# A change to a kernel

A Trainium2 kernel in raw Bass. Each change is traced through the code before it is run; then its result is given, and at the end why.

## The inputs

The reference program's inputs, by name, type and shape:

~~~text
L0_attn_hidden_states: float32 [8, 512, 256]
L0_attn_Wq: float32 [256, 384]
L0_attn_Wk: float32 [256, 384]
L0_attn_Wv: float32 [256, 384]
L0_attn_Wa: float32 [256, 6]
L0_attn_Wb: float32 [256, 6]
L0_attn_Wg: float32 [256, 384]
L0_attn_Wo: float32 [384, 256]
L0_attn_conv_q: float32 [384, 4]
L0_attn_conv_k: float32 [384, 4]
L0_attn_conv_v: float32 [384, 4]
L0_attn_rms_w: float32 [64]
L0_ffn_centroids: float32 [16, 256]
L0_ffn_gate_bias: float32 [16]
L0_ffn_wg_s: float32 [256, 256]
L0_ffn_wu_s: float32 [256, 256]
L0_ffn_wd_s: float32 [256, 256]
L0_ffn_wg: float32 [16, 256, 128]
L0_ffn_wu: float32 [16, 256, 128]
L0_ffn_wd: float32 [16, 128, 256]
L1_attn_W_K: float32 [16, 128, 256]
L1_attn_W_Q: float32 [16, 128, 256]
L1_attn_W_V: float32 [16, 128, 256]
L1_attn_W_O: float32 [256, 2048]
L1_ffn_lut: float32 [16]
L1_ffn_gate_idx: int32 [688, 256]
L1_ffn_up_idx: int32 [688, 256]
L1_ffn_down_idx: int32 [256, 688]
~~~

## The kernel

This version passes the check below. Parts that the changes do not touch are left out, as marked.

~~~python
from contextlib import ExitStack
import math
import numpy as np
import concourse.bass as bass
from concourse import mybir
ALU = mybir.AluOpType
ACT = mybir.ActivationFunctionType
F32 = mybir.dt.float32
F32R = mybir.dt.float32r
BF16 = mybir.dt.bfloat16
I32 = mybir.dt.int32
AX_X = mybir.AxisListType.X
P = 128
NB, T, D = 8, 512, 256
NT = T // P
# ... lines 16 to 23 left out
NH, DH = 16, 128
# ... lines 25 to 58 left out
NG = NB * NH
# ... lines 60 to 67 left out
LN_PARTS = (1, 4, 8, 11, 14)
def two_layer_program(nc, x_in, w0, wab, cw, invf, rmsw, wo0, cent, gbias, wexp, iota16, tri, tileno, wpair, fidx, lut, out):
    ctx = ExitStack()
    with ctx:
# ... lines 72 to 77 left out
        x1 = nc.dram_tensor("x1_between_stages", [NB, T, D], F32, kind="Internal").ap()
        bank = [ctx.enter_context(nc.psum_tensor(f"bank{i}", [P, 512], F32)) for i in range(8)]
# ... lines 80 to 93 left out
        with ExitStack() as first_layer:
# ... lines 95 to 98 left out
            ge_even, go_even = (sa(name, [P, RT, T]) for name in ("ge0", "go0"))
            w8 = [sa(f"w8_{part}", [P, KD, 8, ROW], F32R) for part in ("high", "low")]
            ge_odd, go_odd = (sa(name, [P, RT, T]) for name in ("ge1", "go1"))
            ge, go = [ge_even, ge_odd], [go_even, go_odd]
            ve, vo, sn, cs, al, be = (sa(name, [P, RT, T]) for name in ("ve", "vo", "sn", "cs", "al", "be"))
            sq = [sa(f"sq{i}", [P, 2, T]) for i in range(2)]
            oe, oo = (sa(name, [P, 2, T]) for name in ("oe", "oo"))
            tt = sa("tt", [P, 4, T])
            ang = [sa(f"ang{i}", [P, T]) for i in range(2)]
            turns = [sa(f"turns{i}", [P, T]) for i in range(2)]
            hT2 = [sa(f"hT2_{part}", [P, 2, KD, T], F32R) for part in ("high", "low")]
# ... lines 110 to 113 left out
            hm = sa("hm", [P, 2, KD, T])
# ... lines 115 to 151 left out
        fa2 = [sb(f"fa2_{part}", [P, NM, T], F32R) for part in ("high", "low")]
        with ExitStack() as experts_pass:
# ... lines 154 to 163 left out
            sx("over_scratch", [P, 10 * T])
# ... lines 165 to 170 left out
        h2 = [split(f"h2{i}", [P, KD, T]) for i in range(2)]
        f2 = split("f2", [P, KD, T])
        yg = sb("yg", [P, NT, 2, D])
        q2 = split("q2", [P, T])
        k2 = split("k2", [P, T])
        v2 = [split(f"v2{i}", [P, NT, 2, DH]) for i in range(2)]
        pr = sb("pr", [P, NT, T])
        p2 = split("p2", [P, 3, T])
        q_first, k_first, p_last = (sb(name, [P, P]) for name in ("q_first", "k_first", "p_last"))
        v_last = [sb(f"v_last{i}", [P, 2, DH]) for i in range(2)]
        z2 = split("z2", [P, T])
# ... lines 182 to 184 left out
        fsg = [sb(f"fsg{i}", [P, T]) for i in range(2)]
        ft = [sb(f"ft{i}", [P, T]) for i in range(2)]
# ... lines 187 to 293 left out
        s_ql = sem("q_split")
        s_kh = sem("k_high")
        s_kl = sem("k_split")
        s_vh = sem("v_high")
        s_vl = sem("v_split")
        s_s = sem("scores_bank")
        s_msk = sem("score_masked_bank")
        s_mx = sem("score_max_bank")
        s_e = sem("exps")
        s_t = sem("probs_transposed_bank")
        s_ph = sem("probs_high_bank")
        s_pl = sem("probs_split_bank")
        s_z = sem("z_product")
        s_zh = sem("z_high")
        s_zl = sem("z_split")
        s_o = sem("out_product_bank")
        s_ob = sem("out_product_added")
        s_ri = sem("row_sum_inverted")
        s_fwh = sem("ffn_weights_high")
        s_fw = sem("ffn_weights_split")
        s_fg = sem("ffn_gate_product")
        s_fu = sem("ffn_up_product")
        s_fs = sem("ffn_silu")
        s_fm = sem("ffn_activation")
        s_fh = sem("ffn_activation_high")
        s_fa = sem("ffn_activation_split")
        s_fd = sem("ffn_down_bank")
        s_fadd = sem("ffn_down_added")
        CONST_DMAS, CONST2_DMAS = 4, 11
        block = ctx.enter_context(nc.Block())
        def stored(engine):
            for i in range(4):
                engine.wait_ge(s_yst[i], 16 * NTILE // 8)
        def first_layer_over(engine):
            engine.wait_ge(s_acc, 2 * NU)
            for i in range(2):
                engine.wait_ge(s_sc[i], 16 * 2 * UT * NU // 2)
        def rows(ap):
            return ap.rearrange("(n p) d -> p n d", p=P)
        def row_parts(r):
            if r == SPLIT_ROW:
                return ((slice(0, P), 1, slice(P // 2, ROW)), (slice(0, P // 2), 0, slice(P, ROW)))
            return ((slice(0, P), r // 2, slice(0, P)),)
        GATES = ((4, 0), (5, 0), (4, 1), (5, 1), (4, 2), (5, 2), (6, 0), (7, 0), (6, 1), (7, 1), (6, 2), (7, 2))
        SCORE_BANKS = ((0, 2), (1,), (3,))
        PROB_TILES = ((0,), (1, 3), (2,))
        PROB_COLS = (4 * P, 3 * P, 2 * P)
        LAST = NT - 1
        def score(i):
            if i == 0:
                return bank[2][:, 3 * P:4 * P]
            return bank[{2: 2, 1: 3, 3: 4}[i]][:, 0:(i + 1) * P]
        DIAGONALS = (bank[2][:, 2 * P:4 * P], bank[3][:, P:2 * P], bank[4][:, 3 * P:4 * P])
        def prob_at(j):
            return ((0, 0), (1, 0), (2, 0), (1, 3 * P))[j]
        @block.sync
        def _(sp):
            def load_unit(u):
                if u >= 3:
                    sp.wait_ge(s_x1s[u % 3], 32 * (u // 3))
                for ab in range(2):
                    sp.dma_start(xu[u % 3][ab][:], rows(x_in[2 * u + ab, :, :])).then_inc(s_x[u % 3], 16)
            load_unit(0)
            for dst, src in ((w8raw[:, :, 0:6, :], w0), (wabs[:], wab), (cws[:], cw), (invfs[:], invf)):
                sp.dma_start(dst, src).then_inc(s_const, 16)
            for dst, src in ((rmsws[:], rmsw), (wo_all[:], wo0[0:P]), (wo_rest[0:P // 2], wo0[P:ROW]),
                             (wo_rest[P // 2:P], wo0[P:ROW]), (cents[:], cent), (gbiass[:], gbias), (iotas[:], iota16),
                             (before32, tri), (tilenos[:], tileno), (luts[:], lut),
                             (wsh[:], wexp[NEXP:NE].rearrange("e p n -> p e n"))):
                sp.dma_start(dst, src).then_inc(s_const2, 16)
            for u in range(1, 3):
                load_unit(u)
            sp.wait_ge(s_setup, 1)
            sp.wait_ge(s_hl, 4)
            for n in range(NTILE // 8):
                sp.dma_start(xsort[n * 8 * P:(n + 1) * 8 * P, :].rearrange("(t p) d -> p t d", p=P),
                             zero[:].unsqueeze(1).to_broadcast([P, 8, D])).then_inc(s_zero, 16)
            def load_indices(c):
                if c >= 2:
                    sp.wait_ge(s_lidx, c - 1)
                sp.dma_start(fidxs[:, c, :], fidx[c, :, :]).then_inc(s_fidx[c % 2], 16)
            for u in range(NU):
                for ab in range(2):
                    sp.wait_ge(s_acc, 2 * u + ab + 1)
                    sp.dma_start(x1[2 * u + ab, :, :].rearrange("(n p) d -> p n d", p=P), xu[u % 3][ab][:]
                                 ).then_inc(s_x1s[u % 3], 16)
                if u + 3 < NU:
                    load_unit(u + 3)
                if u == NU - 2:
                    sp.wait_ge(s_pv, 12 * NU)
                    sp.wait_ge(s_pg, 12 * NU)
                    for c in range(EARLY_CHUNKS):
                        load_indices(c)
                    sp.wait_ge(s_gm, RT * NU)
                    sp.wait_ge(s_ms, RT * NU)
                    sp.dma_start(wres[:], wexp[0:NEXP].rearrange("e p n -> p e n")).then_inc(s_wres, 16)
            def pair_weights(p, w):
                return ((s_wr[p], wraw[p][:, 0:4 * D], w[:, 0:4 * D]),
                        (s_wrv[p], wraw[p][:, 4 * D:6 * D], w[:, 4 * D:6 * D]),
# ... lines 393 to 428 left out
        def _(pool):
# ... lines 430 to 512 left out
            for g in range(NG):
                if g + 1 < NG:
                    low_out_weights(g + 1, (g + 1) % 2, (g + 1) // 2 % 2)
                if g + 2 < NG:
                    low_qk_weights(g + 2, g % 2, (g + 2) // 2 % 2)
                n = g // 2 + 2
                if g % 2 and n < NG // 2:
# ... lines 520 to 527 left out
        def _(sc):
            sc.wait_ge(s_made2, 4)
            def high(dst, src, done, scale=1.0):
                sc.activation(dst, src, ACT.Copy, scale=scale).then_inc(done, 1)
            def unit_apply(u, which, src, dst, done, ready):
                sc.wait_ge(ready, u + 1)
                for ab in range(2):
# ... lines 535 to 538 left out
                    ins.then_inc(done, 1)
# ... lines 540 to 543 left out
            def tap_angle(u, r):
                sc.wait_ge(s_pv, 12 * u + 4 * r + 1)
                sc.activation(ang[(RT * u + r) % 2][:], bank[0][:], ACT.Copy,
                              scale=cws[:, r % 2, 0, TAPS - 1:TAPS]).then_inc(s_ft, 1)
            def tap_value(u, r):
                if u >= 1:
                    sc.wait_ge(s_scan, RT * (u - 1) + r + 1)
                for j, dst in enumerate((ve, vo)):
                    sc.wait_ge(s_pv, 12 * u + 4 * r + 3 + j)
                    sc.activation(dst[:, r, :], bank[2 + j][:], ACT.Copy,
                                  scale=cws[:, r % 2, 2 + j, TAPS - 1:TAPS]).then_inc(s_ft, 1)
            def whole_turns(u, r):
# ... lines 556 to 559 left out
                sc.activation(turns[n % 2][:], ang[n % 2][:], ACT.Copy, scale=1.0 / TWO_PI, bias=ROUND
                              ).then_inc(s_n1, 1)
                sc.wait_ge(s_n1, n + 1)
                sc.activation(turns[n % 2][:], turns[n % 2][:], ACT.Copy, bias=-ROUND).then_inc(s_n, 1)
# ... lines 564 to 572 left out
            def gates(u, places):
# ... lines 574 to 585 left out
                for p in places:
                    quant, r = GATES[p]
                    if quant >= 6:
                        dst = (al, be)[quant - 6][:, r, :]
                        sc.wait_ge(s_gr, 12 * u + p + 1)
                        sc.activation(dst, dst, ACT.Copy, scale=0.5, bias=0.5).then_inc(s_ab, 1)
# ... lines 592 to 598 left out
            def spread_rms(u):
                sc.wait_ge(s_rr, u + 1)
                sc.activation(rexp[:], ry48[:].unsqueeze(2).to_broadcast([P, NT * RT * 4, PAIRS]), ACT.Copy
# ... lines 602 to 606 left out
            def router_input(u):
                for j in range(4):
                    sc.wait_ge(s_t2, 4 * u + j + 1)
                    sc.activation(hm[:, j // KD, j % KD, :], bank[(6, 7, 4, 5)[j]][:], ACT.Copy).then_inc(s_hm, 1)
# ... lines 611 to 670 left out
                if y + 1 < NU:
                    unit_apply(y + 1, 0, xu[(y + 1) % 3], xn1, s_xn1, s_ln1)
                for n in range(4):
                    shared_silu(x, n)
                if y + 1 < NU:
                    input_high(y + 1)
            x = NU - 1
            for r in range(RT):
                squares(x, r)
            spread_rms(x)
            router_norm(x)
            router_input(x)
            router_exp(x)
            for n in range(4):
                shared_silu(x, n)
            def tile_input(t):
                sc.wait_ge(s_et, t + 1)
                if t >= 2:
                    sc.wait_ge(s_eg, t - 1)
                sc.activation(xT[t % 2][:].rearrange("p k n -> p (k n)"), bank[t % 2][:, 0:D], ACT.Copy
                              ).then_inc(s_ex2, 1)
            def tile_silu(t):
                sc.wait_ge(s_eg, t + 1)
                if t >= 2:
                    sc.wait_ge(s_ea, t - 1)
                sc.activation(esg[t % 2][:], bank[2 + t % 2][:, 0:P], ACT.Silu).then_inc(s_es, 1)
            def tile_turned(t):
                sc.wait_ge(s_eu, t + 1)
                if t >= 2:
                    sc.wait_ge(s_ed, t - 1)
                sc.activation(ehT[t % 2][:], bank[4 + t % 2][:, 0:P], ACT.Copy).then_inc(s_ec, 1)
            def tile_result(t):
                n = t // 2
                sc.wait_ge(s_ed, t + 1)
                if t % 2 == 0 and n >= 4:
                    sc.wait_ge(s_yst[n % 4], 16 * (n // 4))
                sc.activation(ey[n % 4][:, t % 2, :], bank[6 + t % 2][:, 0:D], ACT.Copy).then_inc(s_ey, 1)
            def store_tiles(n):
                sc.wait_ge(s_ey, 2 * n + 2)
                sc.dma_start(ysort[2 * n * P:2 * (n + 1) * P, :].rearrange("(t p) d -> p t d", p=P), ey[n % 4][:]
                             ).then_inc(s_yst[n % 4], 16)
            def layer_norm_high(n, b, dst, bank0):
# ... lines 713 to 722 stand in the diff
            def high_v(c, src):
                sc.wait_ge(s_v, c + 1 + 3 * START)
                n = 2 - c % 2
                if c % 2:
                    sc.activation(v_last[c // 2 % 2][:].rearrange("p h n -> p (h n)"), src[:, D:2 * D], ACT.Copy)
                high(v2[c // 2 % 2][0][:, 2 * (c % 2):2 * (c % 2) + n].rearrange("p t h n -> p (t h n)"),
                     src[:, 0:n * D], s_vh)
            def high_qk_weights(g):
                e, r = g % 2, g // 2 % 2
                sc.wait_ge(s_wr[r], 16 * (g // 4 + 1))
                if g >= 2:
                    sc.wait_ge(s_k, g - 1 + 2 * START)
                high(wqk2[e][0][:].rearrange("p c k n -> p (c k n)"), wraw[r][:, 2 * e * D:2 * (e + 1) * D], s_wqh)
            def high_v_weights(n):
                r = n % 2
                sc.wait_ge(s_wrv[r], 16 * (n // 2 + 1))
                if n >= 2:
                    sc.wait_ge(s_v, 2 * n - 2 + 3 * START)
                high(wv2[r][0][:].rearrange("p k n -> p (k n)"), wraw[r][:, 4 * D:6 * D], s_wvh)
            def high_out_weights(g):
                e, r = g % 2, g // 2 % 2
                sc.wait_ge(s_wro[r], 16 * (g // 4 + 1))
                if g >= 2:
                    sc.wait_ge(s_o, 2 * g - 2 + 3 * START)
                high(wo2[e][0][:], wraw_o[r][:, e, :], s_woh)
            def high_ffn_weights(n):
                if n == 0:
                    sc.wait_ge(s_lut, NB * LUTN)
                high(fw2[0][:, n * FC:(n + 1) * FC], fws[:, n * FC:(n + 1) * FC], s_fwh)
            for t in range(NTILE + 4):
                if t < NTILE:
                    tile_input(t)
                if t >= 5 and t % 2 == 1:
                    store_tiles((t - 5) // 2)
                if 0 <= t - 1 < NTILE:
                    tile_silu(t - 1)
                if 0 <= t - 2 < NTILE:
                    tile_turned(t - 2)
                if 0 <= t - 3 < NTILE:
                    tile_result(t - 3)
                if t == 40:
                    high_qk_weights(0)
                    high_qk_weights(1)
                    high_v_weights(0)
                    high_v_weights(1)
                    high_out_weights(0)
            def softmax(g):
                for n, tiles in enumerate(SCORE_BANKS):
                    sc.wait_ge(s_mx, 3 * g + n + 1)
                    for i in tiles:
                        ins = sc.activation(pr[:, i, 0:(i + 1) * P], score(i), ACT.Exp, scale=-1.0, bias=negmax[:, i:i + 1],
                                            accum_out=rsum[:, i:i + 1])
                ins.then_inc(s_e, 1)
# ... lines 776 to 783 stand in the diff
                high(z2[0][:], bank[0][:], s_zh)
            def silu(b, m):
                sc.wait_ge(s_fg, b * NM + m + 1)
                if b * NM + m >= 2:
                    sc.wait_ge(s_fm, b * NM + m - 1)
                used = slice(0, P if m < NFULL else P // 2)
                sc.activation(fsg[m % 2][used, :], bank[6][used, :], ACT.Silu).then_inc(s_fs, 1)
            def high_unit(b, m):
                sc.wait_ge(s_fm, b * NM + m + 1)
                if m == 0 and b >= 1:
                    sc.wait_ge(s_fd, 2 * b)
                used = slice(0, P if m < NFULL else P // 2)
                high(fa2[0][used, m, :], ft[m % 2][used, :], s_fh)
            def store_out(b):
                sc.wait_ge(s_fadd, 2 * b + 2)
                sc.dma_start(rows(out[b, :, :]), xs[b % 3][:]).then_inc(s_st2[b % 3], 16)
            def head(g):
# ... lines 801 to 813 stand in the diff
                if b > 0 and 0 <= h - H_UNIT < NM:
                    silu(b - 1, h - H_UNIT)
                if b + 1 < NB and h == H_TURN2:
                    layer_norm_high(2, b + 1, h2[(b + 1) % 2], 6)
                if g % 2 and g // 2 + 2 < NG // 2:
                    high_v_weights(g // 2 + 2)
                if g < FFN_PARTS:
                    high_ffn_weights(g)
                high_z(g)
                if b > 0 and h == H_STORE:
# ... lines 824 to 830 stand in the diff
                head(g)
            last = NB - 1
            layer_norm_high(3, last, f2, 6)
            silu(last, 0)
            for m in range(NM):
                if m + 1 < NM:
                    silu(last, m + 1)
                high_unit(last, m)
            store_out(last)
            for i in range(3):
                sc.wait_ge(s_st2[i], 16 * len(range(i, NB, 3)))
        @block.vector
        def _(v):
            v.sem_inc(s_ob, START)
            for state in (fill[0], ntile[0], newest, free_tile, expert_of, zero):
                v.memset(state[:], 0.0)
            v.memset(one16[:], 1.0)
            v.memset(all_bf[:], 1.0).then_inc(s_setup, 1)
            linked = [0]
            def link(ins):
                linked[0] += 1
                ins.then_inc(s_l0, 1)
                v.wait_ge(s_l0, linked[0])
            def rsqrt_seed(y_, a_, n, link):
                link(v.tensor_scalar(y_[:, 0:n].bitcast(I32), a_[:, 0:n].bitcast(I32), -0.5, RSQRT_SEED,
                                     ALU.mult, ALU.add))
            def rsqrt_step(y_, t_, a_, n, link):
                link(v.tensor_tensor(t_[:, 0:n], y_[:, 0:n], y_[:, 0:n], ALU.mult))
                link(v.scalar_tensor_tensor(t_[:, 0:n], t_[:, 0:n], -0.5, a_[:, 0:n], ALU.mult, ALU.mult))
                link(v.scalar_tensor_tensor(y_[:, 0:n], t_[:, 0:n], 1.5, y_[:, 0:n], ALU.add, ALU.mult))
            def rsqrt(y_, t_, a_, n, link):
                rsqrt_seed(y_, a_, n, link)
                for _ in range(3):
                    rsqrt_step(y_, t_, a_, n, link)
            def low(parts, src, done, at=lambda part: part[:], scale=None):
                high_ = at(parts[0]).bitcast(F32)
                if scale is None:
                    v.tensor_tensor(at(parts[1]), src, high_, ALU.subtract).then_inc(done, 1)
                else:
                    v.scalar_tensor_tensor(at(parts[1]), src, scale, high_, ALU.mult, ALU.subtract).then_inc(done, 1)
            def layer_norm_low(n, b, dst, bank0):
                for k in range(KD):
# ... lines 873 to 878 left out
            def unit_norm(which, done):
# ... lines 880 to 887 left out
                v.scalar_tensor_tensor(nb_[:], mv_[:, :, 0], -0.5, ry_[:], ALU.mult, ALU.mult).then_inc(done, 1)
# ... lines 889 to 899 left out
            def conv_rest(dst, src, r, quant, done, count):
                for s in range(1, TAPS):
                    ins = v.scalar_tensor_tensor(dst[:, s:T], src[:, 0:T - s], tap(r, quant, s), dst[:, s:T],
# ... lines 903 to 905 left out
                ins.then_inc(done, 1)
                v.wait_ge(done, count)
# ... lines 908 to 915 left out
            def conv_value(u, r):
                for j, dst in enumerate((ve, vo)):
                    v.wait_ge(s_ft, 9 * u + 3 * r + 2 + j)
                    conv_rest(dst[:, r, :], bank[2 + j], r, 2 + j, s_cb[2 + j], RT * u + r + 1)
            def reduce_angle(u, r):
                n = RT * u + r
                a, n_ = ang[n % 2][:], turns[n % 2][:]
                v.wait_ge(s_n, n + 1)
                link(v.scalar_tensor_tensor(a, n_, -PI_HI, a, ALU.mult, ALU.add))
                link(v.scalar_tensor_tensor(a, n_, -PI_LO, a, ALU.mult, ALU.add))
# ... lines 926 to 982 left out
            def router_weights(u):
                for c, chosen in enumerate((pick, r2)):
# ... lines 985 to 991 left out
            def places(u):
# ... lines 993 to 1011 left out
                for c, chosen in enumerate((pick, r2)):
# ... lines 1013 to 1112 left out
                for n in range(2):
                    shared_product(x, n)
                places(x)
                router_weights(x)
                for n in range(2, 4):
                    shared_product(x, n)
                if y + 1 < NU:
                    input_low(y + 1)
                for ab in range(2):
                    shared_add(x, ab)
            x = NU - 1
            for r in range(RT):
                rotate_scan(x, r)
            unpack_to(sum(EARLY_ENTRIES[:1]))
            rms(x)
            for r in range(RT):
                gated(x, r)
            for ab in range(2):
                unpack_to(sum(EARLY_ENTRIES[:ab + 2]))
                residual(x, ab)
                unit_stats(1, xu[x % 3], ab)
            unit_norm(1, s_ln2)
            unpack_to(sum(EARLY_ENTRIES[:4]))
            router_picks(x)
            shared_product(x, 0)
            places(x)
            router_weights(x)
            for n in range(1, 4):
                shared_product(x, n)
            for ab in range(2):
                shared_add(x, ab)
            v.sem_inc(s_col, 1)
            v.wait_ge(s_rowp, 1)
            v.tensor_copy(expert_row[:], bank[7][0:1, 0:NTILE]).then_inc(s_row, 1)
            def tile_product(t):
                v.wait_ge(s_es, t + 1)
                if t >= 2:
                    v.wait_ge(s_eu, t - 1)
                v.tensor_tensor(eh[t % 2][:], esg[t % 2][:], bank[2 + t % 2][:, P:2 * P], ALU.mult).then_inc(s_ea, 1)
            early = sum(EARLY_ENTRIES)
            unpack_to(early)
            for t in range(NTILE):
# ... lines 1155 to 1163 stand in the diff
                v.wait_ge(s_vh, c + 1)
                n = 2 - c % 2
                low(v2[c // 2 % 2], src[:, 0:n * D], s_vl,
                    lambda part: part[:, 2 * (c % 2):2 * (c % 2) + n].rearrange("p t h n -> p (t h n)"))
            def norm_stats(n, b):
                if n == 2:
                    v.wait_ge(s_mix, 2 * b + 2)
                else:
                    v.wait_ge(s_ob, NH * (b + 1) + START)
                for i in range(NT):
                    ins = v.bn_stats(stats[:, i, :], xs[b % 3][:, i, :])
                ins.then_inc(s_lnc[n], 1)
            def norm_chain(n, b, part):
                done = [LN_PARTS[part]]
                v.wait_ge(s_lnc[n], b * LN_LINKS + done[0])
                def link(ins):
                    done[0] += 1
                    ins.then_inc(s_lnc[n], 1)
                    v.wait_ge(s_lnc[n], b * LN_LINKS + done[0])
                if part == 0:
                    v.tensor_tensor(mv[:, :, 0], stats[:, :, 1], stats[:, :, 4], ALU.add)
                    v.tensor_tensor(rt[:, 0:NT], stats[:, :, 1], stats[:, :, 4], ALU.subtract)
                    link(v.tensor_tensor(mv[:, :, 1], stats[:, :, 2], stats[:, :, 5], ALU.add))
                    v.tensor_scalar(mv[:, :, 0], mv[:, :, 0], 0.5, None, ALU.mult)
                    v.tensor_scalar(mv[:, :, 1], mv[:, :, 1], 1.0 / D, EPS, ALU.mult, ALU.add)
                    link(v.tensor_tensor(rt[:, 0:NT], rt[:, 0:NT], rt[:, 0:NT], ALU.mult))
                    link(v.scalar_tensor_tensor(va[:, 0:NT], rt[:, 0:NT], 0.25, mv[:, :, 1], ALU.mult, ALU.add))
                elif part == 1:
                    rsqrt_seed(ry, va, NT, link)
                    rsqrt_step(ry, rt, va, NT, link)
                else:
                    rsqrt_step(ry, rt, va, NT, link)
                assert done[0] == LN_PARTS[part + 1]
            def norm_chain_whole(n, b):
                for part in range(len(LN_PARTS) - 1):
                    norm_chain(n, b, part)
            def norm_apply(n, b):
                if n == 3:
                    v.wait_ge(s_hTp[2], min(b + 2, NB))
                else:
                    if b >= 2:
                        v.wait_ge(s_hTp[3], b - 1)
# ... lines 1206 to 1209 left out
            def score_max(g):
                for n, tiles in enumerate(SCORE_BANKS):
                    v.wait_ge(s_s, 3 * g + n + 1)
                    for i in tiles:
# ... lines 1214 to 1216 left out
            def low_probs(g):
                for n in range(3):
                    v.wait_ge(s_ph, 3 * g + n + 1)
                    low(p2, bank[2 + n][:, 0:PROB_COLS[n]], s_pl, lambda part: part[:, n, 0:PROB_COLS[n]])
# ... lines 1221 to 1238 left out
                ins.then_inc(s_ob, 1)
            def ffn_product(b, m):
                v.wait_ge(s_fs, b * NM + m + 1)
                if m < NFULL:
                    v.wait_ge(s_fu, b * NFULL + m + 1)
                if b * NM + m >= 2:
                    v.wait_ge(s_fa, b * NM + m - 1)
                if m < NFULL:
                    v.tensor_tensor(ft[m % 2][:], fsg[m % 2][:], bank[7][:], ALU.mult).then_inc(s_fm, 1)
                else:
                    v.tensor_tensor(ft[m % 2][0:P // 2, :], fsg[m % 2][0:P // 2, :], bank[6][P // 2:P, :],
                                    ALU.mult).then_inc(s_fm, 1)
            def ffn_low(b, m):
                v.wait_ge(s_fh, b * NM + m + 1)
                used = slice(0, P if m < NFULL else P // 2)
                if b == 0 and m == NFULL:
                    for part in fa2:
                        v.memset(part[P // 2:P, m, :].bitcast(F32), 0.0)
                low(fa2, ft[m % 2][used, :], s_fa, lambda part: part[used, m, :])
            def ffn_add(b, n):
                v.wait_ge(s_fd, 2 * b + n + 1)
                x2 = xs[b % 3][:, 2 * n:2 * n + 2, :].rearrange("p n d -> p (n d)")
                v.tensor_tensor(x2, bank[6 + n][:], x2, ALU.add).then_inc(s_fadd, 1)
            def head(g):
                b, h = divmod(g, NH)
                score_max(g)
                if g > 0:
                    add_out(g - 1)
                if b > 0:
                    if h == H_STATS3:
                        norm_stats(3, b - 1)
                    if 0 <= h - H_CHAIN3 < 4:
                        norm_chain(3, b - 1, h - H_CHAIN3)
                    if h == H_APPLY3:
                        norm_apply(3, b - 1)
                if b + 1 < NB:
                    if 0 <= h - H_MIX < 2:
                        mix(b + 1, h - H_MIX)
                    if h == H_STATS2:
                        norm_stats(2, b + 1)
                    if 0 <= h - H_CHAIN2 < 4:
                        norm_chain(2, b + 1, h - H_CHAIN2)
# ... lines 1281 to 1290 stand in the diff
                if b > 0:
                    if h == H_TURN3:
                        layer_norm_low(3, b - 1, f2, 6)
                    if 0 <= h - H_UNIT < NM:
                        ffn_product(b - 1, h - H_UNIT)
                    if 0 <= h - H_DOWN < 2:
                        ffn_add(b - 1, h - H_DOWN)
                if b + 1 < NB and h == H_TURN2:
                    layer_norm_low(2, b + 1, h2[(b + 1) % 2], 6)
                low_z(g)
            def mix(b, c):
                if c == 0:
                    v.wait_ge(s_x1[b % 3], 16 * (b // 3 + 1))
                    for i in range(NT):
                        v.wait_ge(s_yg[i], 32 * (b + 1))
                else:
                    v.wait_ge(s_mix, 2 * b + 1)
                for i in range(NT):
                    t = b * NT + i
                    ins = v.scalar_tensor_tensor(xs[b % 3][:, i, :], yg[:, i, c, :], wts[:, t, c:c + 1],
                                                 xs[b % 3][:, i, :], ALU.mult, ALU.add)
                ins.then_inc(s_mix, 1)
            stored(v)
            v.wait_ge(s_x1[0], 16)
            for i in range(NT):
                v.wait_ge(s_yg[i], 32)
                for c in range(2):
                    link(v.scalar_tensor_tensor(xs[0][:, i, :], yg[:, i, c, :], wts[:, i, c:c + 1], xs[0][:, i, :],
                                                ALU.mult, ALU.add))
                ins = v.bn_stats(stats[:, i, :], xs[0][:, i, :])
            ins.then_inc(s_lnc[2], 1)
            v.sem_inc(s_mix, 2)
# ... lines 1323 to 1329 stand in the diff
                head(g)
            last = NB - 1
            add_out(NG - 1)
            norm_stats(3, last)
            norm_chain_whole(3, last)
            norm_apply(3, last)
            layer_norm_low(3, last, f2, 6)
            ffn_product(last, 0)
            for m in range(NM):
                if m + 1 < NM:
                    ffn_product(last, m + 1)
                ffn_low(last, m)
            for n in range(2):
                ffn_add(last, n)
        @block.tensor
        def _(pe):
            mm = pe.matmul
            for s, n in ((s_o, 3), (s_v, 3), (s_k, 2)):
                pe.sem_inc(s, n * START)
            pe.wait_ge(s_made2, 4)
            def mm3(dst, w, x, start, stop):
                mm(dst, w[0], x[0], start=start, stop=False)
                mm(dst, w[0], x[1], start=False, stop=False)
                return mm(dst, w[1], x[0], start=False, stop=stop)
            def parts(pair, at):
                return [at(t) for t in pair]
            def project3(dst, w_at, x):
                for k in range(KD):
                    ins = mm3(dst, [w_at(part, k) for part in range(2)], parts(x, lambda t: t[:, k, :]),
                              k == 0, k == KD - 1)
                return ins
            def unit_turn(u, src, ready, banks, done):
                for ab in range(2):
                    pe.wait_ge(ready, 2 * u + ab + 1)
                    for k in range(KD):
                        for i in range(NT):
                            ins = pe.transpose(bank[banks[ab * KD + k]][:, i * P:(i + 1) * P],
                                               src[ab][:, i, k * P:(k + 1) * P], ident[:])
                        ins.then_inc(done, 1)
            def rows_product(dst, quant, r):
                for at, ab, cols in row_parts(r):
                    for k in range(KD):
                        ins = mm3(dst[at, :], parts(w8, lambda t: t[:, k, quant, cols]),
                                  parts(hT2, lambda t: t[:, ab, k, :]), k == 0, k == KD - 1)
# ... lines 1374 to 1387 left out
            def square_sums(u, r):
# ... lines 1389 to 1392 left out
                for i in range(NT):
                    dst = bank[6][:, (i * RT + r) * 4:(i * RT + r + 1) * 4]
                    mm(dst, sq[n % 2][:, 0, i * P:(i + 1) * P], headsum[:], start=True, stop=False)
                    ins = mm(dst, sq[n % 2][:, 1, i * P:(i + 1) * P], headsum[:], start=False, stop=True)
# ... lines 1397 to 1406 left out
            def out_product(u, ab):
# ... lines 1408 to 1413 left out
                for i in range(NT):
                    for par, src in enumerate((ge[u % 2], go[u % 2])):
                        mm(dst(i), src[:, 2 * ab, i * P:(i + 1) * P], wo_all[:, par, :],
                           start=(i % 2 == 0 and par == 0), stop=False)
                for i in range(NT):
                    for par, src in enumerate((ge[u % 2], go[u % 2])):
                        ins = mm(dst(i), src[half, SPLIT_ROW, i * P:(i + 1) * P], wo_rest[half, par, :], start=False,
# ... lines 1421 to 1425 left out
            def router_logits(u):
                pe.wait_ge(s_hm, 4 * u + 4)
                for i in range(UT):
                    for k in range(KD):
                        ins = mm(bank[6][:, i * NEXP:(i + 1) * NEXP], hm[:, i // NT, k, i % NT * P:(i % NT + 1) * P],
                                 cents[:, k, :], start=(k == 0), stop=(k == KD - 1))
                ins.then_inc(s_lg, 1)
            def shared_gate_up(u, n):
# ... lines 1434 to 1439 left out
                for part, done in ((0, s_sg), (1, s_su)):
                    for k in range(KD):
                        at = k * D + part * P
                        ins = mm(bank[b0 + part][:], wsh[:, e, at:at + P], hm[:, ab, k, :], start=(k == 0),
                                 stop=(k == KD - 1))
                    ins.then_inc(done, 1)
            def router_ranks(u):
# ... lines 1447 to 1450 left out
                mm(bank[0][:, 0:UT * NEXP], before[:], chosen, start=True, stop=False)
                for i in range(1, UT):
                    mm(bank[0][:, i * NEXP:UT * NEXP], all_bf[:], chosen[:, 0:(UT - i) * NEXP], start=False,
                       stop=(i == UT - 1))
                for i in range(UT):
                    ins = mm(bank[0][:, UT * NEXP:(UT + 1) * NEXP], all_bf[:], picks[:, i, :], start=(i == 0),
                             stop=(i == UT - 1))
                ins.then_inc(s_rk, 1)
            def shared_down(u, ab):
                pe.wait_ge(s_sp, 4 * u + 3 + ab)
                for i in range(NT):
                    for e in range(NSHARED):
                        ins = mm(bank[(4, 6)[ab] + i // 2][:, (i % 2) * D:(i % 2 + 1) * D],
# ... lines 1464 to 1541 left out
            mm(bank[7][0:1, 0:NTILE], expert_of[:], ident[:, 0:NTILE], start=True, stop=True).then_inc(s_rowp, 1)
# ... lines 1543 to 1550 left out
            def tile_gate_up(t, e):
                pe.wait_ge(s_ex2, t + 1)
                for k in range(KD):
                    ins = mm(bank[2 + t % 2][:, 0:D], xT[t % 2][:, k, :],
# ... lines 1555 to 1560 left out
            def tile_down(t, e):
# ... lines 1562 to 1564 left out
                mm(bank[6 + t % 2][:, 0:D], ehT[t % 2][:],
# ... lines 1566 to 1586 left out
                if g % NH == 0:
                    pe.wait_ge(s_hTv[2], (g // NH + 1) * KD)
                project3(bank[0][:], lambda part, k: wqk2[e][part][:, 0, k, :], h_).then_inc(s_q, 1)
                project3(bank[1][:], lambda part, k: wqk2[e][part][:, 1, k, :], h_).then_inc(s_k, 1)
            def make_v(c, dst):
                n, half = divmod(c, 2)
                h_ = h2[n // NPAIR % 2]
                pe.wait_ge(s_wv, n + 1)
                if c % NH == 0:
                    pe.wait_ge(s_hTv[2], (c // NH + 1) * KD)
                for i in range(2):
                    for k in range(KD):
                        at = (2 * half + i) * P
                        ins = mm3(dst[:, 2 * i * DH:2 * (i + 1) * DH], parts(h_, lambda t: t[:, k, at:at + P]),
                                  parts(wv2[n % 2], lambda t: t[:, k, :]), k == 0, k == KD - 1)
                ins.then_inc(s_v, 1)
            def turn(n, b):
                pe.wait_ge(s_xn[n], b + 1)
                for k in range(KD):
                    for i in range(NT):
                        ins = pe.transpose(bank[6 + k][:, i * P:(i + 1) * P], xn[:, i, k * P:(k + 1) * P], ident[:])
                ins.then_inc(s_hTp[n], 1)
            def scores(g):
                pe.wait_ge(s_ql, g + 1)
                pe.wait_ge(s_kl, g + 1)
                for tiles in SCORE_BANKS:
                    for i in tiles:
                        if i == 0:
                            ins = mm(score(i), q_first[:], k_first[:], start=True, stop=True)
                        else:
                            ins = mm3(score(i), parts(q2, lambda t: t[:, i * P:(i + 1) * P]),
                                      parts(k2, lambda t: t[:, 0:(i + 1) * P]), True, True)
                    ins.then_inc(s_s, 1)
            def transpose_probs(g):
                pe.wait_ge(s_e, g + 1)
                for tiles in PROB_TILES:
                    for j in tiles:
                        n, c = prob_at(j)
                        for i in range(j, NT):
                            at = c + (i - j) * P
                            ins = pe.transpose(bank[2 + n][:, at:at + P], pr[:, i, j * P:(j + 1) * P], ident[:])
                    ins.then_inc(s_t, 1)
# ... lines 1629 to 1645 stand in the diff
                pe.wait_ge(s_zl, g + 1)
                pe.wait_ge(s_ob, g + START)
                for n in range(2):
                    for i in (2 * n, 2 * n + 1):
                        ins = mm3(bank[6 + n][:, (i % 2) * D:(i % 2 + 1) * D],
                                  parts(z2, lambda t: t[:, i * P:(i + 1) * P]), parts(wo2[g % 2], lambda t: t[:]),
                                  True, True)
                    ins.then_inc(s_o, 1)
            gate, up, rest, down = zip(ffn_weights(0), ffn_weights(1))
            def ffn_unit(b, m):
                if b == 0 and m == 0:
                    pe.wait_ge(s_fw, FFN_PARTS)
                if m == 0:
                    pe.wait_ge(s_hTv[3], (b + 1) * KD)
                if m == NFULL:
                    project3(bank[6][:], lambda part, k: rest[part][:, k, :], f2).then_inc(s_fg, 1)
                    return
                project3(bank[6][:], lambda part, k: gate[part][:, k, m * P:(m + 1) * P], f2).then_inc(s_fg, 1)
                project3(bank[7][:], lambda part, k: up[part][:, k, m * P:(m + 1) * P], f2).then_inc(s_fu, 1)
            def ffn_down(b, n):
                pe.wait_ge(s_fa, (b + 1) * NM)
                for i in (2 * n, 2 * n + 1):
                    for m in range(NM):
                        ins = mm3(bank[6 + n][:, (i % 2) * D:(i % 2 + 1) * D],
                                  parts(fa2, lambda t: t[:, m, i * P:(i + 1) * P]), [w[:, m, :] for w in down],
                                  m == 0, m == NM - 1)
                ins.then_inc(s_fd, 1)
            def extra(g):
                b, h = divmod(g, NH)
                if b > 0:
                    if h == H_TURN3:
                        pe.wait_ge(s_ob, g + START)
                        turn(3, b - 1)
                    if 0 <= h - H_UNIT < NM:
                        pe.wait_ge(s_ob, g + START)
                        ffn_unit(b - 1, h - H_UNIT)
                    if 0 <= h - H_DOWN < 2:
                        pe.wait_ge(s_ob, g + START)
                        ffn_down(b - 1, h - H_DOWN)
                if b + 1 < NB and h == H_TURN2:
                    pe.wait_ge(s_ob, g + START)
                    turn(2, b + 1)
# ... lines 1688 to 1698 left out
            def head(g):
# ... lines 1700 to 1702 left out
                if g + 1 < NG:
                    make_qk(g + 1)
                transpose_probs(g)
                if g + 2 < NG:
# ... lines 1707 to 1709 left out
                if g + 1 < NG:
                    pe.wait_ge(s_ql, g + 2)
                make_z(g)
                if g + 1 < NG:
# ... lines 1714 to 1720 left out
            for g in range(NG):
                head(g)
            last = NB - 1
            project_out(NG - 1)
            pe.wait_ge(s_ob, NG + START)
# ... lines 1726 to 1733 left out
_OUT = (NB, T, D)
def kernel(**inputs):
# ... lines 1736 to 1746 left out
    cq, ck, cv = (a["L0_attn_conv_" + c].T for c in "qkv")
# ... lines 1748 to 1753 left out
    cent = kt(a["L0_ffn_centroids"].T)
# ... lines 1755 to 1775 left out
    fidx = np.concatenate([kt(gi[full].T).reshape(P, -1), kt(ui[full].T).reshape(P, -1), kt(rest.T).reshape(P, -1),
                           padded(di.T, NM * P).reshape(NM, P, D).transpose(1, 0, 2).reshape(P, -1)], 1)
# ... lines 1778 to 1792 left out
~~~

## The check

Each version is built for the chip and then run in the instruction-level simulator with its race detector on. The run must end, and the outputs must be finite and agree with the reference within bounds. A version can fail by a data race, a semaphore race, a deadlock, NaN or inf, wrong values, a read of memory that it has not written, or a refusal by the build. The simulator fills memory that was never written with NaN and refuses most reads of bytes that still belong to an earlier tile. The race detector takes semaphore waits and drains, with what follows from them, as order. Queue order serves between TensorE's matmuls and transposes, except in the row-tile case below; on another engine it does not order a compute instruction's write after an earlier compute instruction's read, whatever the distance. It also counts as data races, when nothing orders them, two engines on one PSUM bank and 32-partition quadrant, reads included; two matmuls from different row tiles of one tiling mode into one bank and quadrant; and two Pool instructions in which different Q7 cores both read or both write the same 16 partitions, the cores being counted from each operand's start partition. A wait on an engine's compute instruction covers its earlier compute instructions. Most reads of SBUF or PSUM bytes last written under another tensor's name are refused, padding included.

## Change 1, to the kernel above

~~~diff
--- before.py
+++ after.py
@@ -713,10 +713,11 @@
                 sc.wait_ge(s_hTp[n], b + 1)
                 for k in range(KD):
                     high(dst[0][:, k, :], bank[bank0 + k][:], s_hTa[n])
-            def high_qk(g):
+            def high_q(g):
                 sc.wait_ge(s_q, g + 1)
                 sc.activation(q_first[:], bank[0][:, 0:P], ACT.Copy, scale=SCALE)
                 high(q2[0][:, P:T], bank[0][:, P:T], s_qh, SCALE)
+            def high_k(g):
                 sc.wait_ge(s_k, g + 1 + 2 * START)
                 sc.activation(k_first[:], bank[1][:, 0:P], ACT.Copy)
                 high(k2[0][:], bank[1][:], s_kh)
@@ -776,8 +777,8 @@
             def high_probs(g):
                 for n in range(3):
                     sc.wait_ge(s_t, 3 * g + n + 1)
-                    if LAST in PROB_TILES[n]:
-                        sc.activation(p_last[:], bank[2 + n][:, LAST * P:T], ACT.Copy)
+                    if n == 2:
+                        sc.activation(p_last[:], bank[3][:, LAST * P:T], ACT.Copy)
                     high(p2[0][:, n, 0:PROB_COLS[n]], bank[2 + n][:, 0:PROB_COLS[n]], s_ph)
             def high_z(g):
                 sc.wait_ge(s_z, g + 1)
@@ -801,13 +802,17 @@
                 b, h = divmod(g, NH)
                 softmax(g)
                 if g + 1 < NG:
-                    high_qk(g + 1)
-                    high_out_weights(g + 1)
+                    high_q(g + 1)
+                high_probs(g)
+                if g + 1 < NG:
+                    high_k(g + 1)
                 if b > 0 and H_UNIT < h <= H_UNIT + NM:
                     high_unit(b - 1, h - H_UNIT - 1)
-                high_probs(g)
                 if g + 2 < NG:
                     high_v(g + 2, bank[5][:])
+                if g + 1 < NG:
+                    high_out_weights(g + 1)
+                if g + 2 < NG:
                     high_qk_weights(g + 2)
                 if b > 0 and h == H_TURN3:
                     layer_norm_high(3, b - 1, f2, 6)
@@ -824,7 +829,8 @@
                     store_out(b - 1)
             stored(sc)
             layer_norm_high(2, 0, h2[0], 6)
-            high_qk(0)
+            high_q(0)
+            high_k(0)
             high_v(0, bank[5][:])
             high_v(1, bank[2][:])
             for g in range(NG):
@@ -1155,9 +1161,10 @@
                 tile_product(t)
                 unpack_to(early + (t + 1) * (NB * LUTN - LATE_ENTRIES - early) // NTILE)
             unpack_to(NB * LUTN)
-            def low_qk(g):
+            def low_q(g):
                 v.wait_ge(s_qh, g + 1)
                 low(q2, bank[0][:, P:T], s_ql, lambda part: part[:, P:T], scale=SCALE)
+            def low_k(g):
                 v.wait_ge(s_kh, g + 1)
                 low(k2, bank[1][:], s_kl)
             def low_v(c, src):
@@ -1281,10 +1288,12 @@
                     if h == H_APPLY2:
                         norm_apply(2, b + 1)
                 if g + 1 < NG:
-                    low_qk(g + 1)
+                    low_q(g + 1)
+                low_probs(g)
+                if g + 1 < NG:
+                    low_k(g + 1)
                 if b > 0 and H_UNIT < h <= H_UNIT + NM:
                     ffn_low(b - 1, h - H_UNIT - 1)
-                low_probs(g)
                 invert_sums(g)
                 if g + 2 < NG:
                     low_v(g + 2, bank[5][:])
@@ -1323,7 +1332,8 @@
             norm_chain_whole(2, 0)
             norm_apply(2, 0)
             layer_norm_low(2, 0, h2[0], 6)
-            low_qk(0)
+            low_q(0)
+            low_k(0)
             low_v(0, bank[5][:])
             low_v(1, bank[2][:])
             for g in range(NG):
@@ -1629,17 +1639,16 @@
             def make_z(g):
                 pe.wait_ge(s_vl, 2 * (g // 2) + 2)
                 done = 0
-                for n, tiles in enumerate(PROB_TILES):
+                for n, t_ in ((0, 0), (1, 1), (2, 2), (2, LAST)):
                     pe.wait_ge(s_pl, 3 * g + n + 1)
-                    for t_ in tiles:
-                        n_, c = prob_at(t_)
-                        done += 1
-                        if t_ == LAST:
-                            ins = mm(bank[0][:, t_ * P:T], v_last[g // 2 % 2][:, g % 2, :], p_last[:],
-                                     start=done == 1, stop=done == NT)
-                            continue
-                        ins = mm3(bank[0][:, t_ * P:T], parts(v2[g // 2 % 2], lambda t: t[:, t_, g % 2, :]),
-                                  parts(p2, lambda t: t[:, n_, c:c + T - t_ * P]), done == 1, done == NT)
+                    n_, c = prob_at(t_)
+                    done += 1
+                    if t_ == LAST:
+                        ins = mm(bank[0][:, t_ * P:T], v_last[g // 2 % 2][:, g % 2, :], p_last[:],
+                                 start=done == 1, stop=done == NT)
+                        continue
+                    ins = mm3(bank[0][:, t_ * P:T], parts(v2[g // 2 % 2], lambda t: t[:, t_, g % 2, :]),
+                              parts(p2, lambda t: t[:, n_, c:c + T - t_ * P]), done == 1, done == NT)
                 ins.then_inc(s_z, 1)
             def project_out(g):
                 pe.wait_ge(s_wo, g + 1)
~~~

### Trace

1. The diff, hunk by hunk.
- Scalar: `high_qk` is split into `high_q` (bank 0, `s_q`, `s_qh`) and `high_k` (bank 1, `s_k`, `s_kh`).
- Scalar `high_probs`: the copy of `bank[3][:, 384:512]` into `p_last` moves from n = 1 to n = 2.
- Scalar `head`: the order becomes `softmax`, `high_q`, `high_probs`, `high_k`, `high_unit`, `high_v`, `high_out_weights`, `high_qk_weights`.
- Scalar prologue: `high_q(0)`, `high_k(0)`.
- Vector: `low_qk` is split into `low_q` and `low_k`.
- Vector `head`: the order becomes `low_q`, `low_probs`, `low_k`, `ffn_low`, `invert_sums`.
- Vector prologue: `low_q(0)`, `low_k(0)`.
- Tensor `make_z`: the tiles run in the order 0, 1, 2, 3 with `s_pl` waits for n = 0, 1, 2, 2; before, the order was 0, 1, 3, 2.

2. Prologues and counts. Both prologues issue the same instructions in the same order as before. Each semaphore gets the same number of increments per head from the same engine, in the same order, so each wait value still names the same increment.

3. The bytes read for `p_last`. `PROB_TILES[1] = (1, 3)`, so the old read was `bank[2 + 1]`, columns 384 to 512. `prob_at(3) = (1, 384)` puts the transposed tile there. The new line names the same bytes, ScalarE may read PSUM, and the transpose into them is covered by `s_t >= 3g + 2`, which ScalarE has already passed at n = 1.

4. Who else is on bank 3 at that moment? For g = 0, ScalarE runs:
- n = 0: `s_t >= 1`, `high` from bank 2, `s_ph` = 1.
- n = 1: `s_t >= 2`, `high(p2[0][:, 1, 0:384], bank[3][:, 0:384], s_ph)`, `s_ph` = 2.
- n = 2: `s_t >= 3`, then `sc.activation(p_last[:], bank[3][:, LAST * P:T], ACT.Copy)`, then `high` from bank 4, `s_ph` = 3.

VectorE in `low_probs(0)` at n = 1 runs `v.wait_ge(s_ph, 2)` and then `low(p2, bank[3][:, 0:384], s_pl, ...)`, a read of bank 3 on all 128 partitions that raises `s_pl` to 2.

5. Is the `p_last` copy ordered against that VectorE read? In the old code the copy stood in front of the n = 1 `high`, so the wait `s_ph >= 2` covered it as an earlier ScalarE instruction. Now the copy is issued after the instruction that raises `s_ph` to 2, and only `s_ph >= 3` covers it. VectorE waits for 3 after its bank 3 read, so the copy is not ordered before the read.

6. The other direction. Between the n = 1 `high` and the copy stands one wait, `sc.wait_ge(s_t, 3 * g + 3)`. That increment sits on the last transpose of `transpose_probs(g)`. In the tensor `head`, `transpose_probs(g)` comes before `make_z(g)`, which holds the printed waits on `s_pl`. The three transpose groups follow one wait, `pe.wait_ge(s_e, g + 1)`, with none between them. The second group must complete before `s_ph` reaches 3g + 2, so no wait placed ahead of `transpose_probs(g)` can carry `s_pl >= 3g + 2`. The VectorE read is therefore not ordered before the copy either.

7. The columns are disjoint, 0 to 384 for VectorE and 384 to 512 for ScalarE. Does that separate them? The Trainium skill, "PSUM — Partial Sum Buffer", states that two different engines on one bank and quadrant collide, a ScalarE read with a VectorE read included, and also at disjoint columns. The check counts the same pair as a data race. Both operands span all four quadrants. The pair exists at g = 0 (`s_ph` 2, `s_t` 3), at g = 64 (194, 195) and at g = 127 (383, 384). This is an unordered bank access in every head.

8. `make_z` and `p_last`. The t_ = 3 matmul waits `s_pl >= 3g + 3`, which follows `s_ph >= 3g + 3`, which covers the copy. The next overwrite of `p_last` follows `s_t >= 3g + 6`, a later TensorE instruction than the matmul that read it, so that reuse is ordered as well.

9. Accumulation in bank 0. Tile 0 writes columns 0 to 512 with `start` true on its first matmul. Tiles 1, 2 and 3 add on columns from 128, 256 and 384. `done` reaches `NT` = 4 on tile 3, which carries `stop` and the `s_z` increment. The sum has the same terms in another order.

10. Deadlock before the race? For g = 0, TensorE runs `make_qk(1)`, then `transpose_probs(0)`, waits `s_ql >= 2`, and runs `make_z(0)`. ScalarE gives `s_e` = 1, `s_qh` = 2, then `s_ph` 1 to 3. VectorE gives `s_ql` = 2, then `s_pl` 1 to 3. The printed `make_z` needs neither `s_kh` nor `s_kl`. `scores(1)` needs `s_kl >= 2`, which `low_k(1)` gives after `low_probs(0)`. The waits in the tensor `head` at lines 1700 to 1702, 1707 to 1709 and 1714 to 1720 are left out. The printed lines show no cycle up to the pair of step 7.

11. `k_first` and `k2` are written later than before, still behind `s_k >= g + 1 + 2 * START`. Bank 1 is read later by both engines, and `scores(g + 1)` with its `s_kl` wait stands before `make_qk(g + 2)` if it is called in the omitted part of `head`. That call is left out.

12. `high_out_weights(g + 1)` moves later and keeps `s_wro` and `s_o >= 2g + 3 * START`. Does a neighbour lose a wait it relied on? That `s_o` wait stood ahead of `high_unit`, `high_probs` and `high_v`. `high_probs(g)` follows `s_t`, which TensorE raises after `make_z(g - 1)` has read `p2`. `high_unit` has `s_fm` and `s_fd`, and `high_v` has `s_v`. Nothing printed depends on the old place; the Pool side `low_out_weights` is left out.

13. `high_unit` and `ffn_low` both move behind the probability step and keep `s_fm`, `s_fh` and `s_fa`. `silu` and `ffn_product` come later in the same `head` as before, so that chain keeps its order.

14. Weighing. No tensor is added and no operand changes engine or memory, so the build should accept the kernel. The fault of steps 5 to 7 holds on every schedule, since no semaphore chain links the ScalarE copy out of `bank[3][:, 384:512]` with the VectorE read of `bank[3][:, 0:384]`, and it is met in head 0. A cycle through omitted waits is only possible and has no support in the printed lines. The forecast is a data race on PSUM bank 3.

Verdict before the run: it fails with a data race (chance of passing: 4 in 100).

### Result

The version failed with a data race.

~~~text
PsumBankConflict: PSUM bank conflict (core 0): DVE READ(bank3) and the earlier Activation READ(bank3) both use PSUM bank 3, partitions 0-31, and nothing orders them: the earlier instruction is Activation instruction #696 and engine DVE is only synchronized with Activation instructions through #695.
Prior Instruction I-3421 : ACT Activation wait:S[probs_transposed_bank]>=3 out=[dt.float32@p_last_set:[[128, 128], [1, 128]]] in=[dt.float32@bank3_set+384:[[512, 128], [1, 128]], 0, 1, 0] func=ActivationFunctionType.Copy 
Current Instruction I-10532 : DVE TensorTensor wait:S[probs_high_bank]>=2 out=[dt.float32r@p2_low_set+512:[[1536, 128], [1, 384]]] in=[dt.float32@bank3_set:[[512, 128], [1, 384]], dt.float32@p2_high_set+512:[[1536, 128], [1, 384]]] op=AluOpType.subtract  update:S[probs_split_bank]++1
~~~

## Trying a fix

Steps 4 to 7 found this: I-3421 (Activation #696, `s_t` wait 3) is the `p_last` copy at n = 2, and I-10532, which waits `s_ph` 2 and reaches only #695, is the bank 3 read in `low_probs(0)`. The copy belongs before the `s_ph` increment at n = 1.

~~~diff
--- before.py
+++ after.py
@@ -778,5 +778,5 @@
                 for n in range(3):
                     sc.wait_ge(s_t, 3 * g + n + 1)
-                    if n == 2:
+                    if n == 1:
                         sc.activation(p_last[:], bank[3][:, LAST * P:T], ACT.Copy)
                     high(p2[0][:, n, 0:PROB_COLS[n]], bank[2 + n][:, 0:PROB_COLS[n]], s_ph)
~~~

At n = 1 the copy precedes the `high` that raises `s_ph` to 3g + 2, so VectorE's existing wait covers it. `s_t >= 3g + 2` covers the transposed bytes and the previous `make_z` read of `p_last`. Counts, the new tile order and the head order stay. The remaining risk is a second fault in the reordered heads, hidden by the early stop; the printed waits show none. Chance of passing: 92 in 100.

The patched version passed the check.

The run confirms that the copy at n = 1 closes the conflict in the simulator and that no second fault follows it; it was not run on a chip. The patch cures the fault. It gives up the copy's later place: VectorE's bank 3 read again waits for that copy. The split heads and the `make_z` tile order stay. The `q_first`, `k_first` and `v_last` copies already precede their signalling `high`, so no other printed copy of this kind needs mending.

## Why change 1 failed

The rule, from the check and the Trainium skill, "PSUM — Partial Sum Buffer": two engines on one bank and quadrant must be ordered, reads and disjoint columns included. That page reports an error status and wrong data for colliding reads, so a chip is harmed when the two overlap (not run). Before the change, the copy's place ahead of the n = 1 `high` let the `s_ph` wait cover it.

The trace in hindsight. The forecast was right, and steps 5 to 7 decided it. Steps 10 to 12 rested in part on left-out lines: the tensor `head` waits, the `scores` call and `low_out_weights`. The failing run stopped at the conflict and could not settle them. The patched version keeps the same reordering of the heads and of `make_z` and runs to the end, so those doubts close for the simulator.

To carry over. When a PSUM read or write moves past a signalling instruction of its engine, check which increment now covers it, and whether another engine released by the earlier increment touches the same bank and quadrant, at any columns, with no other wait that orders the two.
